# A change to a kernel

A Trainium2 kernel in raw Bass. Each change is traced through the code before it is run; then its result is given, and at the end why.

## The inputs

From the reference program:

~~~python
kernel_name = 'mk_flamingo_gated_d1_seqx_r8_21f7b5'
~~~

The reference program's inputs, by name, type and shape:

~~~text
x: float32 [64, 64, 256]
ctx_2048: float32 [64, 64, 256]
g_xattn: float32 [1]
g_ffn: float32 [1]
L0_xattn_Wq: float32 [256, 256]
L0_xattn_Wk: float32 [256, 256]
L0_xattn_Wv: float32 [256, 256]
L0_ffn_w_gate: float32 [1024, 256]
L0_ffn_w_up: float32 [1024, 256]
L0_ffn_w_down: float32 [256, 1024]
~~~

## The kernel

This version passes the check below.

~~~python
import concourse.bass as bass
from concourse import mybir
from contextlib import ExitStack
F32 = mybir.dt.float32
F32R = mybir.dt.float32r
F16 = mybir.dt.float16
BF16 = mybir.dt.bfloat16
I32 = mybir.dt.int32
ALU = mybir.AluOpType
ACT = mybir.ActivationFunctionType
AX = mybir.AxisListType
BATCH, SEQ, DIM = 64, 64, 256
HEADS, HD = 32, 8
HIDDEN = 1024
P = 128
PAIRS = BATCH * SEQ // P
GROUP = 4
GROUPS = PAIRS // GROUP
KD = DIM // P
CH = HIDDEN // P
GRP_T = 8
ROUNDS = 2
TPR = GRP_T // ROUNDS
VW = 2 * HD
LN_EPS, RMS_EPS = 1e-5, 1e-6
RSQRT_BITS = float(0x5F3759DF - (1 << 22))
NEWTON = 3
SCALE = float(HD) ** -0.5
FFN_PIECES = [
    [("D", 0, 0), ("D", 0, 1), ("D", 1, 0), ("D", 1, 1), ("D", 2, 0), ("D", 2, 1)],
    [("D", 3, 0), ("D", 3, 1), ("G", 0), ("U", 0), ("G", 1), ("U", 1)],
    [("G", 2), ("U", 2), ("G", 3), ("U", 3), ("G", 4), ("U", 4)],
    [("G", 5), ("U", 5), ("G", 6), ("U", 6), ("G", 7), ("U", 7)],
]
class Step:
    def __init__(self, turn, half, q, looped):
        self.turn, self.half, self.q, self.looped = turn, half, q, looped
        self.grp = turn * 2 + half
    def back(self, n):
        place = GROUP * self.half + self.q - n
        turns, place = divmod(place, 2 * GROUP)
        return Step(self.turn + turns if turns else self.turn, place // GROUP, place % GROUP, self.looped)
    def exists(self):
        return self.looped or 0 <= GROUP * self.grp + self.q < PAIRS
    def done(self, back=0, per=1):
        return self.grp * (GROUP * per) + per * (self.q - back + 1)
    def part(self, n, per):
        return self.grp * (GROUP * per) + (per * self.q + n)
    def group_count(self, per_group, back, extra=0):
        return self.grp * per_group + (extra - per_group * back)
    def ring(self, n):
        return (GROUP * self.half + self.q) % n
    def pieces(self):
        out = []
        for piece in FFN_PIECES[self.q]:
            back = 2 if piece[0] == "D" else 1
            ok = self.looped or 0 <= self.grp - back < GROUPS
            out.append(piece if ok else None)
        return out
def slots(eng, emit):
    two_groups = [(half, q) for half in range(2) for q in range(GROUP)]
    for half, q in two_groups:
        emit(Step(0, half, q, False))
    with eng.Fori(1, GROUPS // 2) as turn:
        for half, q in two_groups:
            emit(Step(turn, half, q, True))
    for half, q in two_groups[:GROUP + 4]:
        emit(Step(GROUPS // 2, half, q, False))
def run(work, pair, *more):
    if pair.exists():
        work(pair, *more)
def wait(eng, sem, value):
    if not isinstance(value, int) or value > 0:
        eng.wait_ge(sem, value)
def flamingo_block(nc, x, ctx_in, g_attn, g_ffn, w_qkv, w_up, w_down, out):
    x_t = x.rearrange("(i t b) s d -> i t (b s) d", b=P // SEQ, t=2 * GROUP)
    c_t = ctx_in.rearrange("(i t b) s d -> i t (b s) d", b=P // SEQ, t=2 * GROUP)
    out_g = out.rearrange("(i g t b) s d -> i g (b s) t d", b=P // SEQ, t=GROUP, g=2)
    wqkv_d = w_qkv.rearrange("(k p) n -> p k n", p=P)
    wup_d = w_up.rearrange("(k p) n -> p k n", p=P)
    wdn_d = w_down.rearrange("(k p) n -> p k n", p=P)
    stack = ExitStack()
    with stack:
        def sb(name, shape, dt=F32):
            return stack.enter_context(nc.sbuf_tensor(name, shape, dt))
        def sem(name):
            return stack.enter_context(nc.semaphore(name))
        wqkv_hi, wqkv_lo = (sb(f"wqkv_{n}", [P, KD, 3 * DIM], F32R) for n in ("hi", "lo"))
        wup_hi, wup_lo = (sb(f"wup_{n}", [P, KD, 2 * HIDDEN], F32R) for n in ("hi", "lo"))
        wdn_hi, wdn_lo = (sb(f"wdn_{n}", [P, CH, DIM], F32R) for n in ("hi", "lo"))
        stage = sb("stage", [P, 2, 1024])
        ident32 = sb("ident32", [P, P])
        ident16 = sb("ident16", [P, P], F16)
        neg_half = sb("neg_half", [P, 1])
        one_and_half = sb("one_and_half", [P, 1])
        eps = sb("eps", [P, 1])
        gates = sb("gates", [P, 2])
        tgates = sb("tgates", [P, 2])
        ffn_gate = sb("ffn_gate", [P, 1])
        xbuf = sb("xbuf", [P, 4, DIM])
        cbuf = sb("cbuf", [P, 4, DIM])
        st1, mv1, ve1, rstd1 = sb("st1", [P, 6]), sb("mv1", [P, 2]), sb("ve1", [P, 1]), sb("rstd1", [P, 1])
        st2, mv2, ve2, rstd2 = sb("st2", [P, 6]), sb("mv2", [P, 2]), sb("ve2", [P, 1]), sb("rstd2", [P, 1])
        spare = sb("spare", [P, 2])
        xn = sb("xn", [P, 2, DIM])
        tT_hi, tT_lo = (sb(f"tT_{n}", [P, 2 * KD, P], F32R) for n in ("hi", "lo"))
        sq = sb("sq", [P, 2 * DIM])
        ss, half_ms, rqk, nt = (sb(n, [P, 2 * HEADS]) for n in ("ss", "half_ms", "rqk", "nt"))
        qk32 = sb("qk32", [P, 2 * DIM])
        q4 = sb("q4", [P, HEADS, 4, HD], F16)
        k4 = sb("k4", [P, HEADS, 4, HD], F16)
        qT = sb("qT", [P, GRP_T, 2, SEQ], F16)
        kT = sb("kT", [P, GRP_T, 2, 2, SEQ], F16)
        parity = sb("parity", [P, 2])
        vz_flat = sb("vz", [P, 2 * HEADS // 2 * 2 * 2 * VW])
        vz = vz_flat[:, :].rearrange("p (u t b a c) -> p u t b a c", u=2, b=2, a=2, c=VW)
        p32 = sb("p32", [P, ROUNDS, 2, 512])
        oT = sb("oT", [P, 512])
        asum = sb("asum", [P, DIM])
        rinv = sb("rinv", [P, HEADS])
        xr = sb("xr", [P, 8, DIM])
        yn = sb("yn", [P, 2, DIM])
        yT_hi, yT_lo = (sb(f"yT_{n}", [P, 2, KD, 512], F32R) for n in ("hi", "lo"))
        hb = sb("hb", [P, 3, 512])
        h_hi, h_lo = (sb(f"h_{n}", [P, CH, 512], F32R) for n in ("hi", "lo"))
        obuf = sb("obuf", [P, GROUP, DIM])
        bank = [stack.enter_context(nc.psum_tensor(f"bank{i}", [P, 512], F32)) for i in range(8)]
        ffn_ps = bank[0:3]
        tr_ps, qk_ps, o_ps = bank[3:6]
        s_ps = bank[6:8]
        v_ps = tr_ps[:, 0:DIM]
        y_ps = tr_ps[:, DIM:2 * DIM]
        qT_ps, kT_ps = (b[:, :].bitcast(F16) for b in s_ps)
        def ffn_bank(piece):
            kind, n = piece[0], piece[1]
            return ffn_ps[(n if kind == "D" else GROUP + 2 * n + (kind == "U")) % 3]
        names = """x_in0 x_in1 x_in2 x_in3 c_in0 c_in1 c_in2 c_in3 w_in0 w_in1 gate_in out_stored
            zeroed parity_made ident_made const_made w_hi w_lo tanh_g gate_half
            bn1 mv1_done ve1_done rstd1_done xn_done tr_done tT_hi_done tT_lo_done qk_done v_done
            sq_done ss_done half_ms_done seeded newton nt1 nt2 nt3 norm_done hi_q hi_k lo_q lo_k qT_tr kT_tr qT_done kT_done
            v_taken s_done p_done pv_done oT_done o_done rinv_done attn_done x1_done bn2 mv2_done ve2_done rstd2_done yn_done
            y_tr yT_hi_done yT_lo_done up_done tanh_done gt_done h_done h_hi_done h_lo_done
            down_done out_ready""".split()
        S = {n: sem(n) for n in names}
        x_in = [S[f"x_in{i}"] for i in range(4)]
        c_in = [S[f"c_in{i}"] for i in range(4)]
        w_in = [S[f"w_in{i}"] for i in range(2)]
        pieces = [(wqkv_d[:, k, :], wqkv_hi[:, k, :], wqkv_lo[:, k, :]) for k in range(KD)]
        for k in range(KD):
            for u in range(2):
                c = slice(u * HIDDEN, (u + 1) * HIDDEN)
                pieces.append((wup_d[:, k, c], wup_hi[:, k, c], wup_lo[:, k, c]))
        for u in range(2):
            c = slice(4 * u, 4 * u + 4)
            flat = "p k n -> p (k n)"
            pieces.append((wdn_d[:, c, :], wdn_hi[:, c, :].rearrange(flat), wdn_lo[:, c, :].rearrange(flat)))
        QKV_PIECES, UP_PIECES = KD, 3 * KD
        def staged(i):
            return stage[:, i % 2, 0:pieces[i][1].shape[1]]
        def split_in_slot(s):
            if s.looped or s.grp > 0 or not 1 <= s.q <= 3:
                return []
            return [QKV_PIECES + 2 * s.q - 2, QKV_PIECES + 2 * s.q - 1]
        block = stack.enter_context(nc.Block())
        @block.sync
        def _(sp):
            def load_weights(i):
                if i >= 2:
                    sp.wait_ge(S["w_lo"], i - 1)
                dst = staged(i)
                if i >= UP_PIECES:
                    dst = dst.rearrange("p (k n) -> p k n", n=DIM)
                sp.dma_start(dst, pieces[i][0]).then_inc(w_in[i % 2], 16)
            def load_pair(s):
                pair = GROUP * s.half + s.q
                wait(sp, S["x1_done"], s.done(4))
                sp.dma_start(xbuf[:, s.q, :], x_t[s.turn, pair, :, :]).then_inc(x_in[s.q], 16)
                sp.dma_start(cbuf[:, s.q, :], c_t[s.turn, pair, :, :]).then_inc(c_in[s.q], 16)
            load_pair(Step(0, 0, 0, False))
            load_weights(0)
            load_weights(1)
            for q in range(1, GROUP):
                load_pair(Step(0, 0, q, False))
            for col, g in enumerate((g_attn, g_ffn)):
                sp.dma_start(gates[:, col:col + 1], g.partition_broadcast(P)).then_inc(S["gate_in"], 16)
            for i in range(2, len(pieces)):
                load_weights(i)
            for q in range(GROUP):
                load_pair(Step(0, 1, q, False))
            with sp.Fori(1, GROUPS // 2) as turn:
                for half in range(2):
                    for q in range(GROUP):
                        load_pair(Step(turn, half, q, True))
        @block.tensor
        def _(pe):
            mm = nc.tensor.matmul
            def product(o, left, right, first, last):
                (lh, ll), (rh, rl) = left, right
                mm(o, lh, rh, start=first, stop=False)
                mm(o, lh, rl, start=False, stop=False)
                return mm(o, ll, rh, start=False, stop=last)
            def transposes(s):
                pe.wait_ge(c_in[s.q], s.group_count(16, -1))
                wait(pe, S["v_taken"], s.done(1))
                pe.wait_ge(S["xn_done"], s.done())
                for k in range(KD):
                    nc.tensor.transpose(tr_ps[:, k * P:(k + 1) * P], xn[:, s.ring(2), k * P:(k + 1) * P],
                                        ident32[:, :])
                for k in range(KD):
                    last = nc.tensor.transpose(tr_ps[:, (KD + k) * P:(KD + k + 1) * P],
                                               cbuf[:, s.q, k * P:(k + 1) * P], ident32[:, :])
                last.then_inc(S["tr_done"], 1)
            def project(s):
                if not s.looped:
                    pe.wait_ge(S["w_lo"], QKV_PIECES)
                pe.wait_ge(S["tT_hi_done"], s.done())
                pe.wait_ge(S["tT_lo_done"], s.done())
                def one(o, part, col):
                    for k in range(KD):
                        last = product(o, (tT_hi[:, KD * part + k, :], tT_lo[:, KD * part + k, :]),
                                       (wqkv_hi[:, k, col:col + DIM], wqkv_lo[:, k, col:col + DIM]),
                                       k == 0, k == KD - 1)
                    return last
                wait(pe, S["norm_done"], s.done(1))
                one(qk_ps[:, 0:DIM], 0, 0)
                one(qk_ps[:, DIM:2 * DIM], 1, DIM).then_inc(S["qk_done"], 1)
                wait(pe, S["yT_lo_done"], s.done(3))
                one(v_ps, 1, 2 * DIM).then_inc(S["v_done"], 1)
            def qk_transposes(s):
                pe.wait_ge(S["lo_q"], s.done())
                pe.wait_ge(S["lo_k"], s.done())
                wait(pe, S["p_done"], s.done(1, 2 * ROUNDS))
                q_rows = q4[:, :, :, :].rearrange("p (g h) c d -> p g (h c d)", g=GRP_T)
                k_rows = k4[:, :, :, :].rearrange("p (g h) c d -> p g (h c d)", g=GRP_T)
                for rows, ps, done in ((q_rows, qT_ps, "qT_tr"), (k_rows, kT_ps, "kT_tr")):
                    for g in range(GRP_T):
                        last = nc.tensor.transpose(ps[:, g * P:(g + 1) * P], rows[:, g, :], ident16[:, :])
                    last.then_inc(S[done], 1)
            def scores(s, r):
                if r == 0:
                    pe.wait_ge(S["qT_done"], s.done())
                    pe.wait_ge(S["kT_done"], s.done())
                else:
                    pe.wait_ge(S["p_done"], s.part(2, 2 * ROUNDS))
                for tt in range(TPR):
                    g = TPR * r + tt
                    for b in range(2):
                        for u in range(2):
                            rows = slice(SEQ * u, SEQ * (u + 1))
                            o = s_ps[u][:, :].rearrange("p (t b n) -> p t b n", t=TPR, b=2)
                            keys = kT[rows, g, b, :, :].rearrange("p a m -> p (a m)")
                            last = mm(o[:, tt, b, :], keys, qT[rows, g, b, :], start=True, stop=True)
                last.then_inc(S["s_done"], 1)
            def attend(s, r):
                if r == 0:
                    pe.wait_ge(S["v_taken"], s.done())
                    wait(pe, S["attn_done"], s.done(1))
                pe.wait_ge(S["p_done"], s.part(2 * r + 2, 2 * ROUNDS))
                for k in range(TPR // 2):
                    for b in range(2):
                        for j in range(4):
                            tt, u = 2 * k + j // 2, j % 2
                            t = 2 * (TPR * r + tt) + u
                            col = (TPR // 2 * r + k) * P + b * SEQ
                            last = mm(o_ps[32 * j:32 * j + 32, col:col + SEQ],
                                      vz[:, s.ring(2), t, b, :, :].rearrange("p a c -> p (a c)"),
                                      p32[:, r, u, tt * P + b * SEQ:tt * P + (b + 1) * SEQ], start=True, stop=True)
                last.then_inc(S["pv_done"], 1)
            def out_transposes(s):
                pe.wait_ge(S["oT_done"], s.done())
                for k in range(4):
                    cols = slice(k * P, (k + 1) * P)
                    last = nc.tensor.transpose(o_ps[:, cols], oT[:, cols], ident32[:, :])
                last.then_inc(S["o_done"], 1)
            def y_transposes(s):
                pe.wait_ge(S["yn_done"], s.done())
                pe.wait_ge(S["tT_lo_done"], s.done(-3) if s.back(-3).exists() else PAIRS)
                for k in range(KD):
                    last = nc.tensor.transpose(y_ps[:, k * P:(k + 1) * P], yn[:, s.ring(2), k * P:(k + 1) * P],
                                               ident32[:, :])
                last.then_inc(S["y_tr"], 1)
            def ffn_piece(s, i):
                piece = s.pieces()[i]
                if piece is None:
                    return
                if piece[0] == "D":
                    _, j, part = piece
                    if (j, part) == (0, 0):
                        pe.wait_ge(S["h_hi_done"], s.group_count(CH, 1))
                        pe.wait_ge(S["h_lo_done"], s.group_count(CH, 1))
                        if not s.looped:
                            pe.wait_ge(S["w_lo"], len(pieces))
                    if j >= 3 and part == 0:
                        pe.wait_ge(S["out_ready"], s.group_count(GROUP, 2, j - 2))
                    o = ffn_bank(piece)[:, 0:DIM]
                    tok = slice(j * P, (j + 1) * P)
                    for c in range(CH // 2 * part, CH // 2 * (part + 1)):
                        last = product(o, (h_hi[:, c, tok], h_lo[:, c, tok]), (wdn_hi[:, c, :], wdn_lo[:, c, :]),
                                       c == 0, c == CH - 1)
                    if part:
                        last.then_inc(S["down_done"], 1)
                    return
                up, c = piece[0] == "U", piece[1]
                if c == 0 and not up:
                    pe.wait_ge(S["yT_hi_done"], s.group_count(GROUP, 0))
                    pe.wait_ge(S["yT_lo_done"], s.group_count(GROUP, 0))
                    if not s.looped:
                        pe.wait_ge(S["w_lo"], UP_PIECES)
                n = 2 * c + up
                if n < 3:
                    wait(pe, S["out_ready"], s.group_count(GROUP, 2, n + 2) if s.looped or s.grp > 1 else 0)
                elif up:
                    pe.wait_ge(S["gt_done"], s.group_count(CH, 1, c))
                else:
                    pe.wait_ge(S["h_done"], s.group_count(CH, 1, c - 1))
                col = slice(up * HIDDEN + c * P, up * HIDDEN + (c + 1) * P)
                half = 1 - s.half
                for k in range(KD):
                    last = product(ffn_bank(piece)[:, :], (wup_hi[:, k, col], wup_lo[:, k, col]),
                                   (yT_hi[:, half, k, :], yT_lo[:, half, k, :]), k == 0, k == KD - 1)
                last.then_inc(S["up_done"], 1)
            pe.wait_ge(S["ident_made"], 2)
            pe.wait_ge(S["zeroed"], 2)
            def emit(s):
                run(attend, s.back(3), 1)
                run(y_transposes, s.back(4))
                run(project, s.back(1))
                run(qk_transposes, s.back(2))
                ffn_piece(s.back(2), 0)
                run(out_transposes, s.back(3))
                run(transposes, s)
                run(scores, s.back(2), 0)
                ffn_piece(s.back(2), 1)
                ffn_piece(s.back(2), 2)
                run(scores, s.back(2), 1)
                run(attend, s.back(2), 0)
                ffn_piece(s.back(2), 3)
                ffn_piece(s.back(2), 4)
                ffn_piece(s.back(2), 5)
            slots(pe, emit)
        @block.scalar
        def _(act):
            def split_weights(i):
                act.wait_ge(w_in[i % 2], 16 * (i // 2 + 1))
                nc.scalar.activation(pieces[i][1], staged(i), ACT.Copy).then_inc(S["w_hi"], 1)
            def split_more(s):
                for i in split_in_slot(s):
                    split_weights(i)
            def exps(s, r):
                act.wait_ge(S["s_done"], s.part(r + 1, ROUNDS))
                for u in range(2):
                    nc.scalar.activation(p32[:, r, u, :], s_ps[u][:, :], ACT.Exp, scale=SCALE).then_inc(S["p_done"], 1)
            def t_hi(s):
                act.wait_ge(S["tr_done"], s.done())
                nc.scalar.activation(tT_hi[:, :, :].rearrange("p k n -> p (k n)"), tr_ps[:, :],
                                     ACT.Copy).then_inc(S["tT_hi_done"], 1)
            def take_v(s):
                act.wait_ge(S["v_done"], s.done())
                wait(act, S["pv_done"], s.done(2, ROUNDS))
                for b in range(2):
                    heads = v_ps[SEQ * b:SEQ * (b + 1), :].rearrange("p (t a d) -> p t a d", a=2, d=HD)
                    for a in range(2):
                        last = nc.scalar.activation(vz[SEQ * a:SEQ * (a + 1), s.ring(2), :, b, a, 0:HD], heads[:, :, a, :],
                                                    ACT.Copy)
                last.then_inc(S["v_taken"], 1)
            def squares(s):
                act.wait_ge(S["qk_done"], s.done())
                nc.scalar.activation(sq[:, :], qk_ps[:, :], ACT.Square, scale=float(HD) ** -0.5).then_inc(S["sq_done"], 1)
            def y_hi(s):
                act.wait_ge(S["y_tr"], s.done())
                nc.scalar.activation(yT_hi[:, s.half, :, s.q * P:(s.q + 1) * P],
                                     y_ps.rearrange("p (k n) -> p k n", k=KD),
                                     ACT.Copy).then_inc(S["yT_hi_done"], 1)
            def k_high(s):
                act.wait_ge(S["norm_done"], s.done())
                k = qk32[:, DIM:2 * DIM].rearrange("p (h d) -> p h d", d=HD)
                nc.scalar.activation(k4[:, :, 0:4:2, :], k.unsqueeze(2).broadcast_to([P, HEADS, 2, HD]),
                                     ACT.Copy).then_inc(S["hi_k"], 1)
            def take_k(s):
                act.wait_ge(S["kT_tr"], s.done())
                for a in range(2):
                    last = nc.scalar.activation(kT[:, :, :, a, :], kT_ps[:, :].rearrange("p (g b m) -> p g b m", b=2, m=SEQ),
                                                ACT.Copy, scale=parity[:, a:a + 1])
                last.then_inc(S["kT_done"], 1)
            def take_oT(s):
                act.wait_ge(S["pv_done"], s.done(0, ROUNDS))
                nc.scalar.activation(oT[:, :], o_ps[:, :], ACT.Copy).then_inc(S["oT_done"], 1)
            def ffn_event(s, i):
                piece = s.pieces()[i]
                if piece is None or piece[0] == "D":
                    return
                c = piece[1]
                if piece[0] == "G":
                    act.wait_ge(S["up_done"], s.group_count(2 * CH, 1, 2 * c + 1))
                    wait(act, S["h_lo_done"], s.group_count(CH, 1, max(c - 2, 0)))
                    nc.scalar.activation(hb[:, c % 3, :], ffn_bank(piece)[:, :], ACT.Tanh,
                                         scale=0.5).then_inc(S["tanh_done"], 1)
                else:
                    act.wait_ge(S["h_done"], s.group_count(CH, 1, c + 1))
                    nc.scalar.activation(h_hi[:, c, :], hb[:, c % 3, :], ACT.Copy).then_inc(S["h_hi_done"], 1)
            def store_out(s):
                if s.looped or s.grp >= 2:
                    if s.q == 1:
                        act.wait_ge(S["out_ready"], s.group_count(GROUP, 1))
                        act.dma_start(out_g[s.turn - 1, s.half, :, :, :], obuf[:, :, :]).then_inc(S["out_stored"], 16)
                    elif s.q == 2:
                        act.wait_ge(S["out_stored"], s.group_count(16, 1))
            for i in range(QKV_PIECES):
                split_weights(i)
            act.wait_ge(S["gate_in"], 32)
            nc.scalar.activation(tgates[:, :], gates[:, :], ACT.Tanh).then_inc(S["tanh_g"], 1)
            def emit(s):
                run(take_oT, s.back(3))
                run(y_hi, s.back(4))
                run(squares, s.back(1))
                run(take_v, s.back(1))
                run(take_k, s.back(2))
                ffn_event(s.back(2), 0)
                run(t_hi, s)
                run(exps, s.back(2), 0)
                ffn_event(s.back(2), 1)
                ffn_event(s.back(2), 2)
                store_out(s.back(2))
                run(exps, s.back(2), 1)
                run(k_high, s.back(1))
                ffn_event(s.back(2), 4)
                ffn_event(s.back(2), 3)
                split_more(s)
                ffn_event(s.back(2), 5)
            act.wait_ge(S["parity_made"], 2)
            slots(act, emit)
            act.wait_ge(S["out_stored"], 16 * GROUPS)
        @block.vector
        def _(dve):
            v = nc.vector
            v.memset(parity[:, :], 0.0).then_inc(S["parity_made"], 1)
            dve.wait_ge(S["parity_made"], 1)
            for j in range(4):
                last = v.memset(parity[32 * j:32 * j + 32, j % 2:j % 2 + 1], 1.0)
            last.then_inc(S["parity_made"], 1)
            v.memset(one_and_half[:, :], 1.5)
            v.memset(neg_half[:, :], -0.5).then_inc(S["const_made"], 1)
            v.memset(vz_flat[:, :], 0.0).then_inc(S["zeroed"], 1)
            dve.wait_ge(S["zeroed"], 1)
            for a in range(2):
                last = v.memset(vz[SEQ * a:SEQ * (a + 1), :, :, :, a, HD], 1.0)
            last.then_inc(S["zeroed"], 1)
            def split_weights(i):
                dve.wait_ge(S["w_hi"], i + 1)
                v.tensor_tensor(pieces[i][2], staged(i), pieces[i][1].bitcast(F32), ALU.subtract).then_inc(S["w_lo"], 1)
            def split_more(s):
                for i in split_in_slot(s):
                    split_weights(i)
            def first_stats(s):
                dve.wait_ge(x_in[s.q], s.group_count(16, -1))
                v.bn_stats(st1[:, :], xbuf[:, s.q, :]).then_inc(S["bn1"], 1)
            def first_mean(s):
                dve.wait_ge(S["bn1"], s.done())
                v.memset(spare[:, 0:1], 0.0)
                v.bn_aggr(mv1[:, :], st1[:, :]).then_inc(S["mv1_done"], 1)
            def first_norm(s):
                dve.wait_ge(S["rstd1_done"], s.done())
                v.tensor_scalar(xn[:, s.ring(2), :], xbuf[:, s.q, :], mv1[:, 0:1], rstd1[:, 0:1],
                                ALU.subtract, ALU.mult).then_inc(S["xn_done"], 1)
            def t_lo(s):
                dve.wait_ge(S["tT_hi_done"], s.done())
                flat = "p k n -> p (k n)"
                v.tensor_tensor(tT_lo[:, :, :].rearrange(flat), tr_ps[:, :],
                                tT_hi[:, :, :].rearrange(flat).bitcast(F32), ALU.subtract).then_inc(S["tT_lo_done"], 1)
            def sums_of_squares(s):
                dve.wait_ge(S["sq_done"], s.done())
                v.tensor_reduce(ss[:, :], sq[:, :].rearrange("p (h d) -> p h d", d=HD), AX.X, ALU.add).then_inc(S["ss_done"], 1)
            def half_means(s):
                dve.wait_ge(S["ss_done"], s.done())
                v.tensor_scalar(half_ms[:, :], ss[:, :], RMS_EPS, 0.5, ALU.add, ALU.mult).then_inc(S["half_ms_done"], 1)
            def guess(s):
                dve.wait_ge(S["half_ms_done"], s.done())
                v.tensor_scalar(rqk[:, :].bitcast(I32), half_ms[:, :].bitcast(I32), -0.5, RSQRT_BITS,
                                ALU.mult, ALU.add).then_inc(S["seeded"], 1)
            def qk_norm(s):
                dve.wait_ge(S["newton"], s.done(0, NEWTON))
                v.tensor_tensor(qk32[:, :].rearrange("p (h d) -> p h d", d=HD),
                                qk_ps[:, :].rearrange("p (h d) -> p h d", d=HD),
                                rqk[:, :].unsqueeze(2).broadcast_to([P, 2 * HEADS, HD]), ALU.mult).then_inc(S["norm_done"], 1)
            def doubled(w):
                qk = qk32[:, :].rearrange("p (w h d) -> p w h d", w=2, d=HD)
                return qk[:, w, :, :].unsqueeze(2).broadcast_to([P, HEADS, 2, HD])
            def q_high(s):
                dve.wait_ge(S["norm_done"], s.done())
                v.tensor_copy(q4[:, :, 0:2, :], doubled(0)).then_inc(S["hi_q"], 1)
            def q_low(s):
                dve.wait_ge(S["hi_q"], s.done())
                v.tensor_tensor(q4[:, :, 2:4, :], doubled(0), q4[:, :, 0:2, :], ALU.subtract).then_inc(S["lo_q"], 1)
            def inverses(s):
                dve.wait_ge(S["o_done"], s.done())
                v.reciprocal(rinv[:, :], o_ps[:, :].rearrange("p (h c) -> p h c", c=VW)[:, :, HD]).then_inc(S["rinv_done"], 1)
            def normalize(s):
                dve.wait_ge(S["rinv_done"], s.done())
                v.tensor_tensor(asum[:, :].rearrange("p (h d) -> p h d", d=HD),
                                o_ps[:, :].rearrange("p (h c) -> p h c", c=VW)[:, :, 0:HD],
                                rinv[:, :].unsqueeze(2).broadcast_to([P, HEADS, HD]), ALU.mult).then_inc(S["attn_done"], 1)
            def residual(s):
                dve.wait_ge(S["attn_done"], s.done())
                v.scalar_tensor_tensor(out=xr[:, s.ring(8), :], in0=asum[:, :], scalar=tgates[:, 0:1], in1=xbuf[:, s.q, :],
                                       op0=ALU.mult, op1=ALU.add).then_inc(S["x1_done"], 1)
            def second_stats(s):
                dve.wait_ge(S["x1_done"], s.done())
                v.bn_stats(st2[:, :], xr[:, s.ring(8), :]).then_inc(S["bn2"], 1)
            def second_mean(s):
                dve.wait_ge(S["bn2"], s.done())
                v.memset(spare[:, 1:2], 0.0)
                v.bn_aggr(mv2[:, :], st2[:, :]).then_inc(S["mv2_done"], 1)
            def second_norm(s):
                dve.wait_ge(S["rstd2_done"], s.done())
                v.tensor_scalar(yn[:, s.ring(2), :], xr[:, s.ring(8), :], mv2[:, 0:1], rstd2[:, 0:1],
                                ALU.subtract, ALU.mult).then_inc(S["yn_done"], 1)
            def y_lo(s):
                dve.wait_ge(S["yT_hi_done"], s.done())
                cols = slice(s.q * P, (s.q + 1) * P)
                v.tensor_tensor(yT_lo[:, s.half, :, cols], y_ps.rearrange("p (k n) -> p k n", k=KD),
                                yT_hi[:, s.half, :, cols].bitcast(F32), ALU.subtract).then_inc(S["yT_lo_done"], 1)
            def ffn_event(s, i):
                piece = s.pieces()[i]
                if piece is None:
                    return
                if piece[0] == "D":
                    _, j, part = piece
                    if part:
                        dve.wait_ge(S["down_done"], s.group_count(GROUP, 2, j + 1))
                        pair = GROUP * s.half + j
                        v.scalar_tensor_tensor(out=obuf[:, j, :], in0=ffn_bank(piece)[:, 0:DIM], scalar=ffn_gate[:, 0:1],
                                               in1=xr[:, pair, :], op0=ALU.mult, op1=ALU.add).then_inc(S["out_ready"], 1)
                    return
                c = piece[1]
                buf = hb[:, c % 3, :]
                if piece[0] == "G":
                    dve.wait_ge(S["tanh_done"], s.group_count(CH, 1, c + 1))
                    v.scalar_tensor_tensor(out=buf, in0=buf, scalar=1.0, in1=ffn_bank(piece)[:, :],
                                           op0=ALU.add, op1=ALU.mult).then_inc(S["gt_done"], 1)
                else:
                    dve.wait_ge(S["up_done"], s.group_count(2 * CH, 1, 2 * c + 2))
                    dve.wait_ge(S["gt_done"], s.group_count(CH, 1, c + 1))
                    v.tensor_tensor(buf, buf, ffn_bank(piece)[:, :], ALU.mult).then_inc(S["h_done"], 1)
            for i in range(QKV_PIECES):
                split_weights(i)
            dve.wait_ge(S["tanh_g"], 1)
            v.tensor_scalar(ffn_gate[:, :], tgates[:, 1:2], 0.5, None, ALU.mult).then_inc(S["gate_half"], 1)
            dve.wait_ge(S["gate_half"], 1)
            def take_q(s):
                dve.wait_ge(S["qT_tr"], s.done())
                v.tensor_copy(qT[:, :, :, :].rearrange("p g b n -> p (g b n)"), qT_ps[:, :]).then_inc(S["qT_done"], 1)
            def emit(s):
                run(first_stats, s)
                run(first_mean, s)
                run(y_lo, s.back(4))
                run(sums_of_squares, s.back(1))
                run(half_means, s.back(1))
                run(guess, s.back(1))
                run(first_norm, s)
                run(take_q, s.back(2))
                ffn_event(s.back(2), 0)
                run(inverses, s.back(3))
                run(normalize, s.back(3))
                run(residual, s.back(3))
                run(t_lo, s)
                ffn_event(s.back(2), 1)
                run(second_stats, s.back(3))
                run(second_mean, s.back(3))
                ffn_event(s.back(2), 2)
                run(qk_norm, s.back(1))
                run(q_high, s.back(1))
                run(q_low, s.back(1))
                ffn_event(s.back(2), 3)
                run(second_norm, s.back(3))
                ffn_event(s.back(2), 4)
                ffn_event(s.back(2), 5)
                split_more(s)
            slots(dve, emit)
        @block.gpsimd
        def _(pool):
            g = nc.gpsimd
            g.memset(eps[:, :], LN_EPS)
            g.memset(ident32[:, :], 0.0).then_inc(S["const_made"], 1)
            g.memset(ident16[:, :], 0.0).then_inc(S["const_made"], 1)
            pool.wait_ge(S["const_made"], 3)
            for ident in (ident32, ident16):
                g.affine_select(out=ident[:, :], in_=ident[:, :], compare_op=ALU.not_equal, fill=1.0, base=0,
                                pattern=[[-1, P]], channel_multiplier=1).then_inc(S["ident_made"], 1)
            def variance(s, mv, ve, n):
                pool.wait_ge(S["mv" + n + "_done"], s.done())
                g.tensor_tensor(ve[:, :], mv[:, 1:2], eps[:, 0:1], ALU.add).then_inc(S["ve" + n + "_done"], 1)
            def rstd(s, ve, r, n):
                pool.wait_ge(S["ve" + n + "_done"], s.done())
                g.tensor_tensor(r[:, :], ve[:, :], neg_half[:, 0:1], ALU.pow).then_inc(S["rstd" + n + "_done"], 1)
            def newton(s, n):
                if n == 0:
                    pool.wait_ge(S["seeded"], s.done())
                else:
                    pool.wait_ge(S["newton"], s.part(n, NEWTON))
                g.tensor_tensor(nt[:, :], half_ms[:, :], rqk[:, :], ALU.mult).then_inc(S["nt1"], 1)
                pool.wait_ge(S["nt1"], s.part(n + 1, NEWTON))
                g.tensor_tensor(nt[:, :], nt[:, :], rqk[:, :], ALU.mult).then_inc(S["nt2"], 1)
                pool.wait_ge(S["nt2"], s.part(n + 1, NEWTON))
                g.tensor_tensor(nt[:, :], one_and_half[:, 0:1].broadcast_to([P, 2 * HEADS]), nt[:, :],
                                ALU.subtract).then_inc(S["nt3"], 1)
                pool.wait_ge(S["nt3"], s.part(n + 1, NEWTON))
                g.tensor_tensor(rqk[:, :], rqk[:, :], nt[:, :], ALU.mult).then_inc(S["newton"], 1)
            def k_low(s):
                pool.wait_ge(S["hi_k"], s.done())
                k = qk32[:, DIM:2 * DIM].rearrange("p (h d) -> p h d", d=HD)
                g.tensor_tensor(k4[:, :, 1:4:2, :], k.unsqueeze(2).broadcast_to([P, HEADS, 2, HD]), k4[:, :, 0:4:2, :],
                                ALU.subtract).then_inc(S["lo_k"], 1)
            def h_rest(s, i):
                piece = s.pieces()[i]
                if piece is None or piece[0] != "U":
                    return
                c = piece[1]
                pool.wait_ge(S["h_hi_done"], s.group_count(CH, 1, c + 1))
                g.tensor_tensor(h_lo[:, c, :], hb[:, c % 3, :], h_hi[:, c, :].bitcast(F32), ALU.subtract).then_inc(S["h_lo_done"], 1)
            def emit(s):
                run(variance, s, mv1, ve1, "1")
                run(rstd, s, ve1, rstd1, "1")
                run(newton, s.back(1), 0)
                run(newton, s.back(1), 1)
                run(newton, s.back(1), 2)
                h_rest(s.back(2), 1)
                run(variance, s.back(3), mv2, ve2, "2")
                run(rstd, s.back(3), ve2, rstd2, "2")
                run(k_low, s.back(1))
                h_rest(s.back(2), 3)
                h_rest(s.back(2), 5)
            slots(pool, emit)
def kernel(x, ctx_2048, g_xattn, g_ffn, L0_xattn_Wq, L0_xattn_Wk, L0_xattn_Wv,
           L0_ffn_w_gate, L0_ffn_w_up, L0_ffn_w_down):
    import numpy as np
    import concourse.bacc as bacc
    from concourse.bass_utils import run_bass_kernel_spmd
    kv = np.concatenate([np.asarray(L0_xattn_Wk), np.asarray(L0_xattn_Wv)], axis=0)
    w_qkv = np.concatenate([np.asarray(L0_xattn_Wq), kv[0::2], kv[1::2]], axis=0).T
    w_up = np.concatenate([np.asarray(L0_ffn_w_gate), np.asarray(L0_ffn_w_up)], axis=0).T
    arrays = {
        "x": x, "ctx_in": ctx_2048, "g_attn": g_xattn, "g_ffn": g_ffn,
        "w_qkv": w_qkv, "w_up": w_up, "w_down": np.asarray(L0_ffn_w_down).T,
    }
    nc = bacc.Bacc("TRN2", target_bir_lowering=False, num_devices=1)
    args = []
    for name, a in arrays.items():
        a = arrays[name] = np.ascontiguousarray(a)
        args.append(nc.dram_tensor(name, a.shape, mybir.dt.from_np(a.dtype), kind="ExternalInput").ap())
    args.append(nc.dram_tensor("out", (BATCH, SEQ, DIM), F32, kind="ExternalOutput").ap())
    flamingo_block(nc, *args)
    r = run_bass_kernel_spmd(nc, [arrays], core_ids=[0])
    return r.results[0]["out"]
~~~

## The check

Each version is built for the chip and then run in the instruction-level simulator with its race detector on. The run must end, and the outputs must be finite and agree with the reference within bounds. A version can fail by a data race, a semaphore race, a deadlock, NaN or inf, wrong values, a read of memory that it has not written, or a refusal by the build. The simulator fills memory that was never written with NaN and refuses most reads of bytes that still belong to an earlier tile. The race detector takes semaphore waits and drains, with what follows from them, as order. Queue order serves between TensorE's matmuls and transposes, except in the row-tile case below; on another engine it does not order a compute instruction's write after an earlier compute instruction's read, whatever the distance. It also counts as data races, when nothing orders them, two engines on one PSUM bank and 32-partition quadrant, reads included; two matmuls from different row tiles of one tiling mode into one bank and quadrant; and two Pool instructions in which different Q7 cores both read or both write the same 16 partitions, the cores being counted from each operand's start partition. A wait on an engine's compute instruction covers its earlier compute instructions. Most reads of SBUF or PSUM bytes last written under another tensor's name are refused, padding included.

## Change 1, to the kernel above

~~~diff
--- before.py
+++ after.py
@@ -177,6 +177,8 @@
                 sp.dma_start(xbuf[:, s.q, :], x_t[s.turn, pair, :, :]).then_inc(x_in[s.q], 16)
                 sp.dma_start(cbuf[:, s.q, :], c_t[s.turn, pair, :, :]).then_inc(c_in[s.q], 16)
             load_pair(Step(0, 0, 0, False))
+            sp.wait_ge(S["ident_made"], 2)
+            sp.dma_start(kT[:,0,0,:,:].rearrange("p a m -> p (a m)"), ident16[:,:], transpose=True).then_inc(S["gate_in"],16)
             load_weights(0)
             load_weights(1)
             for q in range(1, GROUP):
~~~

### Trace

1. The diff has one hunk, on SP after `load_pair(Step(0, 0, 0, False))`.
   - It adds `sp.wait_ge(S["ident_made"], 2)`.
   - It adds a transposing DMA that reads `ident16` [128,128] F16 and writes `kT[:,0,0,:,:]`, flattened to [128,128] F16, with `gate_in` += 16.
   - No tensor or semaphore is new, and space does not change.

2. Can the new wait block for ever? `ident_made` gets one increment from each `affine_select`, so it reaches 2. Pool first runs `pool.wait_ge(S["const_made"], 3)`. Two of those increments come from its own memsets and one from `v.memset(neg_half[:, :], -0.5)`. DVE reaches that memset after waiting only for `parity_made` 1, which it increments itself. Neither engine needs SP before that point, so the wait ends and there is no cycle.

3. Is `ident16` written before the DMA reads it? The value 2 needs both selects, and the second one writes `ident16`. The read is ordered after the write. PE later only reads `ident16`, so no conflict arises there.

4. Is the transfer legal?
   - The Trainium skill's DMA page asks for an HWDGE issuer, an SBUF destination, a 2-byte dtype, a partition count that is a multiple of 16, and 32-byte SBUF alignment. SP is HWDGE, F16 is 2 bytes, and 128 is a multiple of 16.
   - The strides of `kT` [P, 8, 2, 2, 64] make (a m) one contiguous run of 128 elements, or 256 bytes, so the view has shape [128,128].
   - Several small tensors precede `kT`: 12 + 8 + 8 + 4 bytes, then 40 + 40 + 8 bytes, 120 in all. Packed without padding, `kT` would start off a 32-byte boundary. The allocator's padding is not printed, so alignment remains a modest doubt.
   - This is the only transposing stream, so the two-stream corruption cannot occur.

5. Who increments and waits on `gate_in`?
   - In the passing code there are two DMAs, `gates[:, 0:1]` and `gates[:, 1:2]`, +16 each. The total is 32, and ACT runs `act.wait_ge(S["gate_in"], 32)`. That wait needs every increment.
   - After the change the increments are T (transpose), G0 and G1, for a total of 48. The wait still asks for 32.

6. Which increments can meet 32? T + G0 and T + G1 both can, as can partial counts from the gate DMAs in flight.
   - SP issues T, weight pieces 0 and 1, pairs 1 to 3, then G0 and G1. No SP wait on `gate_in` separates them.
   - The Trainium skill's DMA page states that DMAs in flight sharing a semaphore can fill each other's count, and that completion is not FIFO per issuing engine. Queue order therefore does not rescue the wait.
   - On the likely schedule T finishes first. G0 then brings the count to 32 while G1 may still be in flight.

7. What follows the wait? `nc.scalar.activation(tgates[:, :], gates[:, :], ACT.Tanh)` reads both columns. With T + G0 satisfying the wait, column 1 is not ordered after G1's write. That is an unordered read of `gates`, possibly of unwritten bytes, which would feed `ffn_gate` through `tgates[:, 1:2]`. It is a consequence of the ambiguous wait.

8. Is the new write to `kT` ordered with its later users? The first writer is `take_k` on ACT, with `last.then_inc(S["kT_done"], 1)`. It waits for `kT_tr`, whose chain runs through PE, Pool and DVE from projections. Only `gate_in` reports T's completion, and its wait asks for only 32 of the 48. T's write is therefore formally unordered with `take_k`'s write of `kT[:, :, :, a, :]`. This is a second possible race, many operations later. If T lands early, `take_k` overwrites all of g=0, b=0, so the values would survive.

9. Do other waits move? `w_in`, `x_in` and `c_in` keep their increments and order. SP starts its weight loads only slightly later. `gate_in` has no other waiter.

10. Weighing: deadlock closes in step 2 and the source read closes in step 3. The certain structural fault is a wait for 32 among three increments of 16, met early at the ACT prologue. The data race on `gates` comes from the same spot, directly after that wait, and the `kT` race comes later. The semaphore fault precedes both, so a semaphore race is the forecast. A data-race report is the main alternative, with a smaller chance of a build refusal over alignment.

Verdict before the run: it fails with a semaphore race (chance of passing: 4 in 100).

### Result

The version failed with a semaphore race.

~~~text
SemaphoreRace: Activation (I-3249) waits for semaphore $110 gate_in >= 32, which can be met by SP (I-64) (incremented it to 32) and also by SP (I-65) (incremented it to 48): on hardware the wait may pass after either.
~~~

## Trying a fix

Steps 5 and 6 found this fault: Activation (I-3249) is the wait for `gate_in` >= 32, and SP (I-64) and SP (I-65), reaching 32 and 48, are two of the three increments. The wait must count all 48, which also orders `take_k` after the transpose.

~~~diff
--- before.py
+++ after.py
@@ -410,5 +410,5 @@
             for i in range(QKV_PIECES):
                 split_weights(i)
-            act.wait_ge(S["gate_in"], 32)
+            act.wait_ge(S["gate_in"], 48)
             nc.scalar.activation(tgates[:, :], gates[:, :], ACT.Tanh).then_inc(S["tanh_g"], 1)
             def emit(s):
~~~

Three DMAs add 16 each, so 48 is met only when both gate columns and the transpose have landed, in whatever order. The Tanh and every later ACT write of `kT` then follow them. No cycle arises, since SP needs nothing from this wait before it issues all three DMAs. The remaining risk is a fault of the transposing DMA that the first message hid, such as its alignment; the build having passed makes that small. Chance of passing: 93 in 100.

The patched version passed the check.

The pass confirms that asking for all 48 cures the fault: the wait needs each of the three increments. It was not run on a chip. Nothing of the change is undone, but the Tanh, which needs only the two gate loads, now waits for the transpose too. The same wait places the transpose's write before the writes of `take_k`. `gate_in` has no other waiter, so no second place needs mending.

## Why change 1 failed

The message supplies the deciding rule: a wait that different increments can meet is a semaphore race. The Trainium skill's DMA page agrees, since DMAs in flight on one semaphore can fill each other's count. Before the change 32 was the full total, so the wait needed both gate loads.

A chip could be harmed: ACT's Tanh may read `gates[:, 1:2]` before that load lands, and `ffn_gate` then carries the bad value into the outputs (not run).

The trace in hindsight. The forecast of a semaphore race was right, and steps 5 and 6 decided it. The pass settles step 4's alignment doubt only as far as build and simulator go.

Step 8 goes too far when it rests the order of the `kT` write on `gate_in` alone. ACT also waits on `w_in` for weight loads that SP issues after the transpose. On the chip completion is not FIFO per issuing engine in general, but the DMA page also says that each DMA engine's semaphore increment lands only after that engine's earlier writes. A later load spread over all 16 engines would therefore cover the transpose, while one on fewer engines might not. The weight loads span 128 partitions, for which the page gives 16 engines, so by the page they cover it. The patched version does not depend on this, because its wait counts the transpose itself, so its pass does not test the point.

To carry over. When a DMA is added on an existing semaphore, total its increments again. For each wait on it, check that every increment which the wait does not count is ordered after the wait, or after the increments that it counts. Here nothing gave that order, so the wait was raised to count all three. Check also that some wait covers the added DMA before the bytes it writes are used or overwritten.
